# Expert routing in the AdaLN block: contents of the routed rows that are scattered to DRAM and read back per expert block

A Trainium2 kernel in Tile, reviewed for correctness before it was run.

## The reference

~~~python
import numpy as np
import jax
import jax.numpy as jnp
def _softmax(x, axis=-1):
    return jax.nn.softmax(x, axis=axis)
def _gelu(x):
    return jax.nn.gelu(x, approximate=True)
def _silu(x):
    return jax.nn.silu(x)
def _sigmoid(x):
    return jax.nn.sigmoid(x)
def _layernorm(x, axis=-1, eps=1e-05):
    m = jnp.mean(x, axis=axis, keepdims=True)
    v = jnp.var(x, axis=axis, keepdims=True)
    return (x - m) / jnp.sqrt(v + eps)
def _scatter_add(tgt, idx, src, axis=0):
    return tgt.at[idx].add(src)
def _segment_sum(src, seg, n):
    return jax.ops.segment_sum(src, seg, n)
kernel_name = 'mk_adaln_d1_jaxref_r4_f38356'
def setup_inputs(seed: int=0):
    np.random.seed(seed)
    _w = jnp.asarray
    def _L0_attn_setup():
        import jax, jax.numpy as jnp
        import numpy as np
        HEADS = 16
        DIM_HEAD = 64
        SCALE = DIM_HEAD ** (-0.5)
        key = jax.random.key(seed)
        k1, k2, k3 = jax.random.split(key, 3)
        B, N, D = (4, 1024, 256)
        inner = HEADS * DIM_HEAD
        x = jax.random.normal(k1, (B, N, D), dtype=jnp.float32)
        w_qkv = jax.random.normal(k2, (D, 3 * inner), dtype=jnp.float32) * D ** (-0.5)
        w_out = jax.random.normal(k3, (inner, D), dtype=jnp.float32) * inner ** (-0.5)
        b_out = jnp.zeros((D,), dtype=jnp.float32)
        return {'x': x, 'w_qkv': w_qkv, 'w_out': w_out, 'b_out': b_out}
    _L0_attn_in = _L0_attn_setup()
    def _L0_ffn_setup():
        import jax, jax.numpy as jnp
        import numpy as np
        B, S, F, E, K = (4, 256, 256, 8, 2)
        H = 4 * F
        key = jax.random.key(seed)
        ks = jax.random.split(key, 7)
        def xavier(k, shape):
            fan_in, fan_out = (shape[-2], shape[-1])
            scale = jnp.sqrt(6.0 / (fan_in + fan_out))
            return jax.random.uniform(k, shape, jnp.float32, -scale, scale)
        return {'x': jax.random.normal(ks[0], (B, S, F), jnp.float32), 'Wg': xavier(ks[1], (F, E)), 'bg': jnp.zeros((E,), jnp.float32), 'W1': xavier(ks[2], (E, F, H)), 'b1': jnp.zeros((E, H), jnp.float32), 'W2': xavier(ks[3], (E, H, F)), 'b2': jnp.zeros((E, F), jnp.float32)}
    _L0_ffn_in = _L0_ffn_setup()
    _L0_c = _w((lambda *s: np.random.randn(*s).astype(np.float32) * 0.05)(1, 256))
    _L0_wmod = _w((lambda *s: np.random.randn(*s).astype(np.float32) * 0.05)(256, 6 * 256) * 256 ** (-0.5))
    _d = {'L0_attn_x': _L0_attn_in['x'], 'L0_attn_w_qkv': _L0_attn_in['w_qkv'], 'L0_attn_w_out': _L0_attn_in['w_out'], 'L0_attn_b_out': _L0_attn_in['b_out'], 'L0_ffn_Wg': _L0_ffn_in['Wg'], 'L0_ffn_bg': _L0_ffn_in['bg'], 'L0_ffn_W1': _L0_ffn_in['W1'], 'L0_ffn_b1': _L0_ffn_in['b1'], 'L0_ffn_W2': _L0_ffn_in['W2'], 'L0_ffn_b2': _L0_ffn_in['b2'], 'L0_c': _L0_c, 'L0_wmod': _L0_wmod}
    _x0 = _d['L0_attn_x']
    _d['L0_attn_x'] = jax.random.normal(jax.random.fold_in(jax.random.key(seed), 1), (1, 4096, 256), dtype=_x0.dtype)
    del _x0
    return _d
def reference(L0_attn_x, L0_attn_w_qkv, L0_attn_w_out, L0_attn_b_out, L0_ffn_Wg, L0_ffn_bg, L0_ffn_W1, L0_ffn_b1, L0_ffn_W2, L0_ffn_b2, L0_c, L0_wmod):
    def _L0_attn_ref(x, w_qkv, w_out, b_out):
        import jax, jax.numpy as jnp
        import numpy as np
        HEADS = 16
        DIM_HEAD = 64
        SCALE = DIM_HEAD ** (-0.5)
        B, N, D = x.shape
        inner = HEADS * DIM_HEAD
        qkv = x @ w_qkv
        q, k, v = jnp.split(qkv, 3, axis=-1)
        def to_heads(t):
            return t.reshape(B, N, HEADS, DIM_HEAD).transpose(0, 2, 1, 3)
        q, k, v = (to_heads(q), to_heads(k), to_heads(v))
        q = jax.nn.softmax(q * SCALE, axis=-1)
        k = jax.nn.softmax(k, axis=-2)
        context = jnp.einsum('bhnd,bhne->bhde', q, k)
        out = jnp.einsum('bhde,bhnd->bhne', context, v)
        out = out.transpose(0, 2, 1, 3).reshape(B, N, inner)
        return out @ w_out + b_out
    def _L0_ffn_ref(x, Wg, bg, W1, b1, W2, b2):
        import jax, jax.numpy as jnp
        import numpy as np
        B, S, F, E, K = (4, 256, 256, 8, 2)
        H = 4 * F
        gate_probs = jax.nn.softmax(x @ Wg + bg, axis=-1)
        k = K
        _, top_idx = jax.lax.top_k(gate_probs, k)
        expert_mask = jax.nn.one_hot(top_idx, gate_probs.shape[-1], dtype=gate_probs.dtype).sum(-2)
        selected = gate_probs * expert_mask
        selected = selected / (selected.sum(-1, keepdims=True) + 1e-08)
        h = jax.nn.gelu(jnp.einsum('bsf,efh->bseh', x, W1) + b1)
        expert_out = jnp.einsum('bseh,ehf->bsef', h, W2) + b2[None, None]
        return jnp.einsum('bsef,bse->bsf', expert_out, selected)
    x = L0_attn_x
    mod = (_silu(L0_c) @ L0_wmod).reshape(L0_c.shape[0], 6, 1, -1)
    sa, ca, ga, sb, cb, gb = (mod[:, 0], mod[:, 1], mod[:, 2], mod[:, 3], mod[:, 4], mod[:, 5])
    ga = (2 * (ga >= 0) - 1) * jnp.maximum(jnp.abs(ga), 0.25)
    gb = (2 * (gb >= 0) - 1) * jnp.maximum(jnp.abs(gb), 0.25)
    h = _layernorm(x, axis=-1) * (1 + ca) + sa
    x = x + ga * _L0_attn_ref(h, L0_attn_w_qkv, L0_attn_w_out, L0_attn_b_out)
    h = _layernorm(x, axis=-1) * (1 + cb) + sb
    x = x + gb * _L0_ffn_ref(h, L0_ffn_Wg, L0_ffn_bg, L0_ffn_W1, L0_ffn_b1, L0_ffn_W2, L0_ffn_b2)
    return x
_drawn_inputs = setup_inputs
def setup_inputs(seed=0):
    import zlib
    import numpy as np
    out = dict(_drawn_inputs(seed))
    spreads = {'L0_attn_b_out': (0.0, 0.32),
     'L0_ffn_bg': (0.0, 0.504),
     'L0_ffn_b1': (0.0, 0.512),
     'L0_ffn_b2': (0.0, 0.417)}
    factors = {}
    for name, (base, spread) in spreads.items():
        noise = np.random.default_rng([zlib.crc32(name.encode()), seed]).standard_normal(out[name].shape)
        drawn = base * np.exp(spread * noise) if base else spread * noise
        out[name] = jnp.asarray(drawn.astype(out[name].dtype))
    for name, factor in factors.items():
        out[name] = (out[name] * factor).astype(out[name].dtype)
    return out
~~~

## The kernel before

This version read memory that it had not written, or went out of bounds:

~~~text
RuntimeError: Attempt to read data for sbuf tensor row_2354 (id: 274) accessed memory that's potentially conflicting with
  - wqk_138 (line 135, id: 40)
~~~

~~~python
from contextlib import ExitStack
import concourse.bass as bass
import concourse.tile as tile
from concourse import mybir
from concourse.masks import make_identity
from concourse._compat import with_exitstack
from concourse.ap import dram_disjoint_views
from concourse.bass import IndirectOffsetOnAxis, ds
FP = mybir.dt.float32
I32 = mybir.dt.int32
ENG = mybir.EngineType
AF = mybir.ActivationFunctionType
ALU = mybir.AluOpType
AX = mybir.AxisListType
P = 128
EPS = 1e-5
HEADS = 16
DH = 64
TPC = 4
BLK = 256
BT = BLK // P
@with_exitstack
def adaln_block_kernel(
    ctx: ExitStack,
    tc: tile.TileContext,
    x: bass.AP,
    w_qkv: bass.AP,
    w_out: bass.AP,
    b_out: bass.AP,
    wg: bass.AP,
    bg: bass.AP,
    w1: bass.AP,
    b1: bass.AP,
    w2: bass.AP,
    b2: bass.AP,
    c: bass.AP,
    wmod: bass.AP,
    out: bass.AP,
):
    nc = tc.nc
    _, N, D = x.shape
    INNER = HEADS * DH
    E, _, H = w1.shape
    KB = D // P
    HB = H // P
    PAIRS = HEADS // 2
    CH = TPC * P
    NCH = N // CH
    NT = N // P
    CT = 2
    PPB = 3
    CW = P + 1
    SCALE = DH ** (-0.5)
    NB = 2 * N // BLK + E - 1
    ROW = D + E + 8
    NOWHERE = 1 << 20
    xv = x[0].rearrange("(c p t) d -> c p t d", p=P, t=TPC)
    ov = out[0].rearrange("(c p t) d -> c p t d", p=P, t=TPC)
    const = ctx.enter_context(tc.tile_pool(name="const", bufs=1))
    small = ctx.enter_context(tc.tile_pool(name="small", bufs=4))
    ps_a = ctx.enter_context(tc.tile_pool(name="ps_a", bufs=5, space=bass.MemoryType.PSUM))
    ps_b = ctx.enter_context(tc.tile_pool(name="ps_b", bufs=3, space=bass.MemoryType.PSUM))
    ident = const.tile([P, P], FP, tag="ident", name="ident")
    make_identity(nc, ident)
    ones = const.tile([P, P], FP, tag="ones", name="ones")
    nc.gpsimd.memset(ones, 1.0)
    rank = const.tile([P, 1, E], FP, tag="rank", name="rank")
    for e in range(E):
        nc.gpsimd.memset(rank[:, :, e : e + 1], float(E - e))
    xs = [const.tile([P, TPC, D], FP, tag=f"x{i}", name=f"x{i}") for i in range(NCH)]
    hT = [const.tile([P, KB, CH], FP, tag=f"hT{i}", name=f"hT{i}") for i in range(NCH)]
    mv = const.tile([P, NT, 2], FP, tag="mv", name="mv")
    rstd = const.tile([P, NT], FP, tag="rstd", name="rstd")
    mod_sb = const.tile([P, 4, KB], FP, tag="mod_sb", name="mod_sb")
    ga_bc = const.tile([P, D], FP, tag="ga_bc", name="ga_bc")
    gb_bc = const.tile([P, D], FP, tag="gb_bc", name="gb_bc")
    gab = const.tile([1, D], FP, tag="gab", name="gab")
    b2g = const.tile([E, D], FP, tag="b2g", name="b2g")
    b1T = const.tile([P, E * HB], FP, tag="b1T", name="b1T")
    wg_sb = const.tile([P, KB, E], FP, tag="wg_sb", name="wg_sb")
    bg_bc = const.tile([P, 1, E], FP, tag="bg_bc", name="bg_bc")
    routed = tc.dram_tile([E * N, ROW], FP, name="routed")
    b1_d = tc.dram_tile([E, P, HB], FP, name="b1_d")
    b2_d = tc.dram_tile([E, D], FP, name="b2_d")
    before = const.tile([P, P], FP, tag="before", name="before")
    nc.gpsimd.memset(before, 1.0)
    nc.gpsimd.affine_select(
        before, before, pattern=[[1, P]], compare_op=ALU.is_gt, fill=0.0, base=0, channel_multiplier=-1
    )
    token = const.tile([P, NCH, TPC], I32, tag="token", name="token")
    nc.gpsimd.iota(token, pattern=[[CH, NCH], [1, TPC]], base=0, channel_multiplier=TPC)
    ints = const.tile([P, NB + BT + E], I32, tag="ints", name="ints")
    nc.gpsimd.iota(ints[:, :NB], pattern=[[1, NB]], base=0, channel_multiplier=0)
    nc.gpsimd.iota(ints[:, NB : NB + BT], pattern=[[P, BT]], base=0, channel_multiplier=1)
    nc.gpsimd.iota(ints[:, NB + BT :], pattern=[[1, E]], base=0, channel_multiplier=0)
    nums = const.tile([P, NB + BT + E], FP, tag="nums", name="nums")
    nc.vector.tensor_copy(nums, ints)
    blk_no, slot_no, exp_no = nums[:, :NB], nums[:, NB : NB + BT], nums[:, NB + BT :]
    region = const.tile([P, 1, E], FP, tag="region", name="region")
    nc.vector.tensor_scalar(region[:, 0, :], exp_no, float(N), None, ALU.mult)
    for i in range(NCH):
        nc.sync.dma_start(xs[i], xv[i])
    def transpose_chunk(src, i: int, col_scale: int, col_shift: int):
        for kb in range(KB):
            pt = ps_b.tile([P, CH], FP, tag="b", name="pt")
            for t in range(TPC):
                nc.tensor.transpose(
                    pt[:, t * P : (t + 1) * P], src[:, t, kb * P : (kb + 1) * P], ident
                )
            nc.scalar.activation(
                hT[i][:, kb, :],
                pt,
                AF.Identity,
                bias=mod_sb[:, col_shift, kb : kb + 1],
                scale=mod_sb[:, col_scale, kb : kb + 1],
            )
    def stats(i: int, t: int):
        st = small.tile([P, 6], FP, tag="st", name="st")
        nc.vector.bn_stats(st, xs[i][:, t, :])
        nc.vector.bn_aggr(mv[:, i * TPC + t, :], st)
    def finish_stats():
        nc.vector.tensor_scalar(rstd, mv[:, :, 1], EPS, None, ALU.add)
        nc.scalar.activation(rstd, rstd, AF.Sqrt)
        nc.vector.reciprocal(rstd, rstd)
    def normalise(pool, i: int):
        xn = pool.tile([P, TPC, D], FP, tag="xn", name="xn")
        for t in range(TPC):
            n = i * TPC + t
            nc.vector.tensor_scalar(
                xn[:, t, :], xs[i][:, t, :], mv[:, n, 0:1], rstd[:, n : n + 1],
                ALU.subtract, ALU.mult,
            )
        return xn
    with tc.tile_pool(name="attn", bufs=1) as attn:
        wqk = attn.tile([P, KB, 2 * INNER], FP, tag="wqk", name="wqk")
        wvT = attn.tile([P, PAIRS, D], FP, tag="wvT", name="wvT")
        wo = attn.tile([P, PAIRS, D], FP, tag="wo", name="wo")
        weff = attn.tile([P, KB, D], FP, tag="weff", name="weff")
        ctx_acc = attn.tile([P, PAIRS, CW], FP, tag="ctx_acc", name="ctx_acc")
        with tc.tile_pool(name="setup", bufs=1) as setup:
            c_row = setup.tile([KB, P], FP, tag="c_row", name="c_row")
            wm = setup.tile([P, KB, 6 * D], FP, tag="wm", name="wm")
            wv = setup.tile([P, KB, INNER], FP, tag="wv", name="wv")
            b1_rows = setup.tile([E * HB, P], FP, tag="b1_rows", name="b1_rows")
            bo_row = setup.tile([1, D], FP, tag="bo_row", name="bo_row")
            b2_rows = setup.tile([E, D], FP, tag="b2_rows", name="b2_rows")
            qkv_v = w_qkv.rearrange("(kb p) f -> p kb f", p=P)
            nc.scalar.dma_start(c_row, c[0].rearrange("(kb p) -> kb p", p=P))
            nc.scalar.dma_start(wm, wmod.rearrange("(kb p) f -> p kb f", p=P))
            nc.scalar.dma_start(wqk[:, :, INNER:], qkv_v[:, :, INNER : 2 * INNER])
            nc.scalar.dma_start(wqk[:, :, :INNER], qkv_v[:, :, :INNER])
            nc.scalar.dma_start(wv, qkv_v[:, :, 2 * INNER :])
            nc.gpsimd.dma_start(bo_row, b_out.rearrange("(o f) -> o f", o=1))
            nc.gpsimd.dma_start(b1_rows, b1.rearrange("e (hb p) -> (e hb) p", p=P))
            nc.gpsimd.dma_start(b2_rows, b2)
            nc.gpsimd.dma_start(wg_sb, wg.rearrange("(kb p) e -> p kb e", p=P))
            nc.gpsimd.dma_start(bg_bc, bg.rearrange("(o e) -> o e", o=1).partition_broadcast(P))
            nc.gpsimd.dma_start(wo, w_out.rearrange("(q p) f -> p q f", p=P))
            pc = ps_a.tile([P, KB], FP, tag="a", name="pc")
            nc.tensor.transpose(pc, c_row, ident[:KB, :KB])
            cT = setup.tile([P, KB], FP, tag="cT", name="cT")
            nc.vector.tensor_copy(cT, pc)
            sig = setup.tile([P, KB], FP, tag="sig", name="sig")
            nc.scalar.activation(sig, cT, AF.Exp, scale=-1.0)
            nc.vector.tensor_scalar(sig, sig, 1.0, None, ALU.add)
            nc.vector.reciprocal(sig, sig)
            sc = setup.tile([P, KB], FP, tag="sc", name="sc")
            nc.vector.tensor_tensor(sc, cT, sig, ALU.mult)
            sc_bc = setup.tile([P, KB, P], FP, tag="sc_bc", name="sc_bc")
            for kb in range(KB):
                nc.vector.tensor_scalar(sc_bc[:, kb, :], ones, sc[:, kb : kb + 1], None, ALU.mult)
            pm = ps_a.tile([P, 4, KB], FP, tag="a", name="pm")
            for j, m in enumerate((0, 1, 3, 4)):
                for fb in range(KB):
                    for kb in range(KB):
                        nc.tensor.matmul(
                            pm[:, j, fb : fb + 1],
                            wm[:, kb, m * D + fb * P : m * D + (fb + 1) * P],
                            sc[:, kb : kb + 1],
                            start=(kb == 0),
                            stop=(kb == KB - 1),
                        )
            nc.vector.tensor_copy(mod_sb, pm)
            for j in (1, 3):
                nc.vector.tensor_scalar(mod_sb[:, j, :], mod_sb[:, j, :], 1.0, None, ALU.add)
            for m, g_bc in ((2, ga_bc), (5, gb_bc)):
                pg = ps_a.tile([P, D], FP, tag="a", name="pg")
                for kb in range(KB):
                    nc.tensor.matmul(
                        pg,
                        sc_bc[:, kb, :],
                        wm[:, kb, m * D : (m + 1) * D],
                        start=(kb == 0),
                        stop=(kb == KB - 1),
                    )
                g = setup.tile([P, D], FP, tag=f"g{m}", name=f"g{m}")
                nc.vector.tensor_copy(g, pg)
                mag = setup.tile([P, D], FP, tag=f"mag{m}", name=f"mag{m}")
                nc.vector.tensor_scalar(mag, g, -1.0, None, ALU.mult)
                nc.vector.tensor_tensor(mag, mag, g, ALU.max)
                nc.vector.tensor_scalar(mag, mag, 0.25, None, ALU.max)
                nc.vector.tensor_scalar(g, g, 0.0, 2.0, ALU.is_ge, ALU.mult)
                nc.vector.tensor_scalar(g, g, -1.0, None, ALU.add)
                nc.vector.tensor_tensor(g_bc, g, mag, ALU.mult)
            nc.vector.tensor_tensor(gab, bo_row, ga_bc[0:1, :], ALU.mult)
            nc.vector.tensor_tensor(b2g, b2_rows, gb_bc[0:E, :], ALU.mult)
            pb = ps_a.tile([P, E * HB], FP, tag="a", name="pb")
            nc.tensor.transpose(pb, b1_rows, ident[: E * HB, : E * HB])
            nc.vector.tensor_copy(b1T, pb)
            nc.sync.dma_start(
                b1_d.rearrange("e p h -> p e h"), b1T.rearrange("p (e h) -> p e h", e=E)
            )
            nc.sync.dma_start(b2_d, b2g)
            for q in range(0, PAIRS, 2):
                pv = ps_a.tile([P, 2, D], FP, tag="a", name="pv")
                for j in range(2):
                    for kb in range(KB):
                        nc.tensor.transpose(
                            pv[:, j, kb * P : (kb + 1) * P],
                            wv[:, kb, (q + j) * P : (q + j + 1) * P],
                            ident,
                        )
                nc.vector.tensor_copy(wvT[:, q : q + 2, :], pv)
        kmax = attn.tile([P, PAIRS, NCH], FP, tag="kmax", name="kmax")
        nkmax = attn.tile([P, PAIRS], FP, tag="nkmax", name="nkmax")
        nk_bc = attn.tile([P, INNER], FP, tag="nk_bc", name="nk_bc")
        for i in range(NCH):
            for t in range(TPC):
                stats(i, t)
        finish_stats()
        with tc.tile_pool(name="ln1", bufs=2) as ln1:
            for i in range(NCH):
                transpose_chunk(normalise(ln1, i), i, 1, 0)
                for q in range(PAIRS):
                    pk = ps_a.tile([P, CH], FP, tag="a", name="pkT")
                    for kb in range(KB):
                        nc.tensor.matmul(
                            pk,
                            wqk[:, kb, INNER + q * P : INNER + (q + 1) * P],
                            hT[i][:, kb, :],
                            start=(kb == 0),
                            stop=(kb == KB - 1),
                        )
                    nc.vector.tensor_reduce(kmax[:, q, i : i + 1], pk, AX.X, ALU.max)
            nc.vector.tensor_reduce(nkmax, kmax, AX.X, ALU.max, negate=True)
            for half in range(2):
                pn = ps_a.tile([P, 4, P], FP, tag="a", name="pn")
                for j in range(4):
                    q = half * 4 + j
                    diag = ln1.tile([P, P], FP, tag="diag", name="diag")
                    nc.vector.tensor_scalar(diag, ident, nkmax[:, q : q + 1], None, ALU.mult)
                    nc.tensor.matmul(pn[:, j, :], ones, diag, start=True, stop=True)
                nc.vector.tensor_copy(
                    nk_bc[:, half * 512 : (half + 1) * 512], pn.rearrange("p j n -> p (j n)")
                )
        with tc.tile_pool(name="qk", bufs=2 * CT) as qkp:
            for n0 in range(0, NT, CT):
                tiles = []
                for n in range(n0, n0 + CT):
                    i, t = divmod(n, TPC)
                    h_t = hT[i][:, :, t * P : (t + 1) * P]
                    qs = qkp.tile([P, PAIRS, CW], FP, tag="qs", name="qs")
                    ek = qkp.tile([P, INNER], FP, tag="ek", name="ek")
                    nc.gpsimd.memset(qs[:, :, P : P + 1], 1.0)
                    qv = qs[:, :, :P].rearrange("p q (h d) -> p q h d", d=DH)
                    qmax = small.tile([P, PAIRS, 2, 1], FP, tag="qmax", name="qmax")
                    qsum = small.tile([P, PAIRS, 2, 1], FP, tag="qsum", name="qsum")
                    for half in range(2):
                        pq = ps_a.tile([P, 4, 2, DH], FP, tag="a", name="pq")
                        for kb in range(KB):
                            nc.tensor.matmul(
                                pq.rearrange("p q h d -> p (q h d)"),
                                h_t[:, kb, :],
                                wqk[:, kb, half * 512 : (half + 1) * 512],
                                start=(kb == 0),
                                stop=(kb == KB - 1),
                            )
                        qh = slice(half * 4, half * 4 + 4)
                        nc.vector.tensor_reduce(qmax[:, qh, :, :], pq, AX.X, ALU.max)
                        nc.vector.tensor_tensor(
                            qv[:, qh, :, :],
                            pq,
                            qmax[:, qh, :, :].to_broadcast([P, 4, 2, DH]),
                            ALU.subtract,
                        )
                    nc.scalar.activation(qs[:, :, :P], qs[:, :, :P], AF.Exp, scale=SCALE)
                    for half in range(2):
                        pk = ps_a.tile([P, 512], FP, tag="a", name="pk")
                        for kb in range(KB):
                            nc.tensor.matmul(
                                pk,
                                h_t[:, kb, :],
                                wqk[:, kb, INNER + half * 512 : INNER + (half + 1) * 512],
                                start=(kb == 0),
                                stop=(kb == KB - 1),
                            )
                        cols = slice(half * 512, (half + 1) * 512)
                        nc.vector.tensor_tensor(ek[:, cols], pk, nk_bc[:, cols], ALU.add)
                    nc.scalar.activation(ek, ek, AF.Exp)
                    nc.vector.tensor_reduce(qsum, qv, AX.X, ALU.add)
                    nc.vector.reciprocal(qsum, qsum)
                    nc.gpsimd.tensor_tensor(
                        qv, qv, qsum.to_broadcast([P, PAIRS, 2, DH]), ALU.mult
                    )
                    tiles.append((qs, ek))
                for q0 in range(0, PAIRS, PPB):
                    nq = min(PPB, PAIRS - q0)
                    pctx = ps_b.tile([P, PPB, CW], FP, tag="b", name="pctx")
                    for j in range(nq):
                        q = q0 + j
                        for k, (qs, ek) in enumerate(tiles):
                            nc.tensor.matmul(
                                pctx[:, j, :],
                                ek[:, q * P : (q + 1) * P],
                                qs[:, q, :],
                                start=(k == 0),
                                stop=(k == CT - 1),
                            )
                    acc = ctx_acc[:, q0 : q0 + nq, :]
                    if n0 == 0:
                        nc.vector.tensor_copy(acc, pctx[:, :nq, :])
                    else:
                        nc.vector.tensor_tensor(acc, acc, pctx[:, :nq, :], ALU.add)
        with tc.tile_pool(name="fold", bufs=1) as fold:
            zr = fold.tile([P, PAIRS, 1], FP, tag="zr", name="zr")
            ctxn = fold.tile([P, PAIRS, P], FP, tag="ctxn", name="ctxn")
            m_sb = fold.tile([P, PAIRS, D], FP, tag="m_sb", name="m_sb")
            nc.vector.reciprocal(zr, ctx_acc[:, :, P : P + 1])
            nc.gpsimd.memset(ctxn, 0.0)
            for hh in range(2):
                r = slice(hh * DH, (hh + 1) * DH)
                nc.vector.tensor_tensor(
                    ctxn[r, :, r], ctx_acc[r, :, r], zr[r].to_broadcast([DH, PAIRS, DH]), ALU.mult
                )
            for q in range(0, PAIRS, 2):
                pm2 = ps_a.tile([P, 2, D], FP, tag="a", name="pm2")
                for j in range(2):
                    nc.tensor.matmul(
                        pm2[:, j, :], ctxn[:, q + j, :], wo[:, q + j, :], start=True, stop=True
                    )
                nc.vector.tensor_copy(m_sb[:, q : q + 2, :], pm2)
            for kb in range(KB):
                pw = ps_a.tile([P, D], FP, tag="a", name="pw")
                for q in range(PAIRS):
                    nc.tensor.matmul(
                        pw,
                        wvT[:, q, kb * P : (kb + 1) * P],
                        m_sb[:, q, :],
                        start=(q == 0),
                        stop=(q == PAIRS - 1),
                    )
                nc.vector.tensor_tensor(weff[:, kb, :], pw, ga_bc, ALU.mult)
        for i in range(NCH):
            for t in range(TPC):
                po = ps_a.tile([P, D], FP, tag="a", name="po")
                for kb in range(KB):
                    nc.tensor.matmul(
                        po,
                        hT[i][:, kb, t * P : (t + 1) * P],
                        weff[:, kb, :],
                        start=(kb == 0),
                        stop=False,
                    )
                nc.tensor.matmul(po, ones[0:1, :], gab, start=False, stop=True)
                nc.vector.tensor_tensor(xs[i][:, t, :], xs[i][:, t, :], po, ALU.add)
                stats(i, t)
            nc.sync.dma_start(ov[i], xs[i])
        finish_stats()
    gate = ctx.enter_context(tc.tile_pool(name="gate", bufs=2))
    table = ctx.enter_context(tc.tile_pool(name="table", bufs=1))
    lists = dram_disjoint_views(routed, 2 * NT)
    seen = table.tile([P, E], FP, tag="seen", name="seen")
    nc.vector.memset(seen, 0.0)
    full = [P, TPC, E]
    def per_token(name):
        return gate.tile([P, TPC, 1], FP, tag=name, name=name)
    def per_expert(name):
        return gate.tile(full, FP, tag=name, name=name)
    def first_greatest(hot, src, name):
        best = per_token(f"{name}_best")
        nc.vector.tensor_reduce(best, src, AX.X, ALU.max)
        nc.vector.tensor_tensor(hot, src, best.to_broadcast(full), ALU.is_equal)
        nc.vector.tensor_tensor(hot, hot, rank.to_broadcast(full), ALU.mult)
        nc.vector.tensor_reduce(best, hot, AX.X, ALU.max)
        nc.vector.tensor_tensor(hot, hot, best.to_broadcast(full), ALU.is_equal)
    for i in range(NCH):
        row = gate.tile([P, TPC, ROW], FP, tag="row", name="row")
        for t in range(TPC):
            n = i * TPC + t
            nc.vector.tensor_scalar(
                row[:, t, :D], xs[i][:, t, :], mv[:, n, 0:1], rstd[:, n : n + 1],
                ALU.subtract, ALU.mult,
            )
        transpose_chunk(row, i, 3, 2)
        pl = ps_b.tile(full, FP, tag="b", name="pl")
        for t in range(TPC):
            for kb in range(KB):
                nc.tensor.matmul(
                    pl[:, t, :],
                    hT[i][:, kb, t * P : (t + 1) * P],
                    wg_sb[:, kb, :],
                    start=(kb == 0),
                    stop=(kb == KB - 1),
                )
        prob = per_expert("prob")
        nc.vector.tensor_tensor(prob, pl, bg_bc.to_broadcast(full), ALU.add)
        top = per_token("top")
        nc.vector.tensor_reduce(top, prob, AX.X, ALU.max)
        nc.vector.tensor_tensor(prob, prob, top.to_broadcast(full), ALU.subtract)
        nc.scalar.activation(prob, prob, AF.Exp)
        tot = per_token("tot")
        nc.vector.tensor_reduce(tot, prob, AX.X, ALU.add)
        nc.vector.reciprocal(tot, tot)
        nc.vector.tensor_tensor(prob, prob, tot.to_broadcast(full), ALU.mult)
        hots = gate.tile([P, 2, TPC, E], FP, tag="hots", name="hots")
        first_greatest(hots[:, 0], prob, "hot1")
        rest = per_expert("rest")
        nc.vector.scalar_tensor_tensor(rest, hots[:, 0], -4.0, prob, ALU.mult, ALU.add)
        first_greatest(hots[:, 1], rest, "hot2")
        both = per_expert("both")
        nc.vector.tensor_tensor(both, hots[:, 0], hots[:, 1], ALU.add)
        sel = row[:, :, D : D + E]
        nc.vector.tensor_tensor(sel, prob, both, ALU.mult)
        nc.vector.tensor_reduce(tot, sel, AX.X, ALU.add)
        nc.vector.tensor_scalar(tot, tot, 1e-8, None, ALU.add)
        nc.vector.reciprocal(tot, tot)
        nc.vector.tensor_tensor(sel, sel, tot.to_broadcast(full), ALU.mult)
        nc.vector.tensor_copy(row[:, :, D + E : D + E + 1].bitcast(I32), token[:, i, :].unsqueeze(2))
        upto = per_expert("upto")
        for t in range(TPC):
            nc.vector.tensor_copy(upto[:, t, :], seen)
            nc.vector.tensor_tensor(seen, seen, both[:, t, :], ALU.add)
        pp = ps_b.tile(full, FP, tag="b", name="pp")
        flat = "p t e -> p (t e)"
        nc.tensor.matmul(
            pp.rearrange(flat), before, both.rearrange(flat), start=True, stop=False
        )
        nc.tensor.matmul(pp.rearrange(flat), ones, upto.rearrange(flat), start=False, stop=True)
        place = per_expert("place")
        nc.vector.tensor_tensor(place, pp, region.to_broadcast(full), ALU.add)
        dest = gate.tile([P, 2, TPC, 1], FP, tag="dest", name="dest")
        for k in range(2):
            nc.vector.tensor_tensor(hots[:, k], hots[:, k], place, ALU.mult)
        nc.vector.tensor_reduce(dest, hots, AX.X, ALU.add)
        dest_i = gate.tile([P, 2, TPC], I32, tag="dest_i", name="dest_i")
        nc.vector.tensor_copy(dest_i, dest[:, :, :, 0])
        for t in range(TPC):
            for k in range(2):
                nc.gpsimd.indirect_dma_start(
                    lists[(i * TPC + t) * 2 + k],
                    IndirectOffsetOnAxis(ap=dest_i[:, k, t : t + 1], axis=0),
                    row[:, t, :],
                    None,
                )
    pn = ps_b.tile([P, E], FP, tag="b", name="pcnt")
    nc.tensor.matmul(pn, ones, seen, start=True, stop=True)
    cnt = table.tile([P, 1, E], FP, tag="cnt", name="cnt")
    nc.vector.tensor_copy(cnt[:, 0, :], pn)
    cnt_i = table.tile([P, E], I32, tag="cnt_i", name="cnt_i")
    nc.vector.tensor_scalar(cnt[:, 0, :], cnt[:, 0, :], float(BLK - 1), None, ALU.add)
    nc.vector.tensor_copy(cnt_i, cnt[:, 0, :])
    nc.vector.tensor_scalar(cnt[:, 0, :], cnt[:, 0, :], float(BLK - 1), None, ALU.subtract)
    nc.vector.tensor_scalar(
        cnt_i, cnt_i, BLK.bit_length() - 1, None, ALU.arith_shift_right
    )
    ends = table.tile([P, 1, E], FP, tag="ends", name="ends")
    starts = table.tile([P, 1, E], FP, tag="starts", name="starts")
    nblk = table.tile([P, E], FP, tag="nblk", name="nblk")
    nc.vector.tensor_copy(nblk, cnt_i)
    nc.vector.tensor_copy(ends[:, 0, :], nblk)
    for e in range(1, E):
        nc.vector.tensor_tensor(
            ends[:, 0, e : e + 1], ends[:, 0, e : e + 1], ends[:, 0, e - 1 : e], ALU.add
        )
    nc.vector.tensor_tensor(starts[:, 0, :], ends[:, 0, :], nblk, ALU.subtract)
    wide = [P, NB, E]
    def wide_tile(name):
        return table.tile(wide, FP, tag=name, name=name)
    jb = blk_no.unsqueeze(2).to_broadcast(wide)
    mine = wide_tile("mine")
    off = wide_tile("off")
    tmp = wide_tile("tmp")
    nc.vector.tensor_tensor(mine, jb, starts.to_broadcast(wide), ALU.is_ge)
    nc.vector.tensor_tensor(tmp, jb, ends.to_broadcast(wide), ALU.is_lt)
    nc.vector.tensor_tensor(mine, mine, tmp, ALU.mult)
    nc.vector.tensor_tensor(off, jb, starts.to_broadcast(wide), ALU.subtract)
    nc.vector.tensor_scalar(off, off, float(BLK), None, ALU.mult)
    info = table.tile([P, 3, NB], FP, tag="info", name="info")
    nc.vector.tensor_tensor(tmp, off, region.to_broadcast(wide), ALU.add)
    nc.vector.tensor_tensor(tmp, tmp, mine, ALU.mult)
    nc.vector.tensor_reduce(info[:, 0, :], tmp, AX.X, ALU.add)
    nc.vector.tensor_tensor(tmp, mine, exp_no.unsqueeze(1).to_broadcast(wide), ALU.mult)
    nc.vector.tensor_reduce(info[:, 1, :], tmp, AX.X, ALU.add)
    nc.vector.tensor_tensor(tmp, cnt.to_broadcast(wide), off, ALU.subtract)
    nc.vector.tensor_tensor(tmp, tmp, mine, ALU.mult)
    nc.vector.tensor_reduce(info[:, 2, :], tmp, AX.X, ALU.add)
    where = table.tile([P, 2, NB], I32, tag="where", name="where")
    nc.vector.tensor_copy(where, info[:, 0:2, :])
    wpool = ctx.enter_context(tc.tile_pool(name="experts", bufs=2))
    bpool = ctx.enter_context(tc.tile_pool(name="block", bufs=2))
    rows_out = out[0]
    w1_v = w1.rearrange("e (kb p) h -> e p kb h", p=P)
    w2_v = w2.rearrange("e (hb p) f -> e p hb f", p=P)
    IN_RANGE = "the table holds rows and experts that exist"
    def load(b: int):
        first = nc.values_load(
            where[0:1, 0, b : b + 1], engines=[ENG.SP], min_val=0, max_val=E * N - BLK,
            skip_runtime_bounds_check_because=IN_RANGE,
        )
        e = nc.values_load(
            where[0:1, 1, b : b + 1], engines=[ENG.SP], min_val=0, max_val=E - 1,
            skip_runtime_bounds_check_because=IN_RANGE,
        )
        xg = bpool.tile([P, BT, ROW], FP, tag="xg", name="xg")
        nc.sync.dma_start(xg, routed[ds(first, BLK), :].rearrange("(j p) w -> p j w", p=P))
        w1_sb = wpool.tile([P, KB, H], FP, tag="w1", name="w1_sb")
        nc.sync.dma_start(w1_sb, w1_v[ds(e, 1)].squeeze(0))
        b1_sb = bpool.tile([P, HB], FP, tag="b1", name="b1_sb")
        nc.sync.dma_start(b1_sb, b1_d[ds(e, 1)].squeeze(0))
        w2_sb = wpool.tile([P, HB, D], FP, tag="w2", name="w2_sb")
        nc.sync.dma_start(w2_sb, w2_v[ds(e, 1)].squeeze(0))
        b2_sb = bpool.tile([P, D], FP, tag="b2", name="b2_sb")
        nc.sync.dma_start(b2_sb, b2_d[ds(e, 1)].squeeze(0).partition_broadcast(P))
        return xg, w1_sb, b1_sb, w2_sb, b2_sb
    def prepare(b: int, xg, w1_sb, b1_sb, w2_sb, b2_sb):
        xT = bpool.tile([P, KB, BLK], FP, tag="xT", name="xT")
        for kb in range(KB):
            pt = ps_b.tile([P, BLK], FP, tag="b", name="ptb")
            for j in range(BT):
                nc.tensor.transpose(
                    pt[:, j * P : (j + 1) * P], xg[:, j, kb * P : (kb + 1) * P], ident
                )
            nc.scalar.activation(
                xT[:, kb, :], pt, AF.Identity,
                bias=mod_sb[:, 2, kb : kb + 1], scale=mod_sb[:, 3, kb : kb + 1],
            )
        held = bpool.tile([P, BT], I32, tag="held", name="held")
        nc.vector.tensor_scalar(held, slot_no, info[:, 2, b : b + 1], None, ALU.is_lt)
        who = bpool.tile([P, BT], I32, tag="who", name="who")
        nc.vector.memset(who, NOWHERE)
        nc.vector.copy_predicated(who, held, xg[:, :, D + E].bitcast(I32))
        g = bpool.tile([P, BT, E], FP, tag="g", name="g")
        nc.vector.tensor_tensor(
            g, xg[:, :, D : D + E], mine[:, b : b + 1, :].to_broadcast([P, BT, E]), ALU.mult
        )
        gs = bpool.tile([P, BT], FP, tag="gs", name="gs")
        nc.vector.tensor_reduce(gs, g, AX.X, ALU.add)
        return xT, who, gs
    def hidden(xT, b1_sb, w1_sb):
        gl = bpool.tile([P, HB, BLK], FP, tag="gl", name="gl")
        for hb in range(HB):
            ph = ps_a.tile([P, BLK], FP, tag="a", name="ph")
            for kb in range(KB):
                nc.tensor.matmul(
                    ph,
                    w1_sb[:, kb, hb * P : (hb + 1) * P],
                    xT[:, kb, :],
                    start=(kb == 0),
                    stop=(kb == KB - 1),
                )
            nc.scalar.activation(
                gl[:, hb, :], ph, AF.Gelu_apprx_tanh, bias=b1_sb[:, hb : hb + 1]
            )
        return gl
    def project(gl, w2_sb, b2_sb, who, gs):
        acc = bpool.tile([P, BT, D], FP, tag="acc", name="acc")
        for j in range(BT):
            nc.gpsimd.indirect_dma_start(
                acc[:, j, :], None, rows_out, IndirectOffsetOnAxis(ap=who[:, j : j + 1], axis=0),
                bounds_check=N - 1, oob_is_err=False,
            )
        for j in range(BT):
            nc.vector.scalar_tensor_tensor(
                acc[:, j, :], b2_sb, gs[:, j : j + 1], acc[:, j, :], ALU.mult, ALU.add
            )
        sent = []
        for j in range(BT):
            py = ps_b.tile([P, D], FP, tag="b", name="py")
            for hb in range(HB):
                nc.tensor.matmul(
                    py,
                    gl[:, hb, j * P : (j + 1) * P],
                    w2_sb[:, hb, :],
                    start=(hb == 0),
                    stop=(hb == HB - 1),
                )
            y = bpool.tile([P, D], FP, tag="y", name="y")
            nc.vector.scalar_tensor_tensor(y, py, gs[:, j : j + 1], gb_bc, ALU.mult, ALU.mult)
            nc.vector.tensor_tensor(acc[:, j, :], acc[:, j, :], y, ALU.add)
            ins = nc.gpsimd.indirect_dma_start(
                rows_out, IndirectOffsetOnAxis(ap=who[:, j : j + 1], axis=0), acc[:, j, :], None,
                bounds_check=N - 1, oob_is_err=False,
            )
            for other in sent:
                tc.declare_no_dep(
                    ins.ins, other.ins, reason="a token is at most once among an expert's rows"
                )
            sent.append(ins)
    pending = None
    nxt = load(0)
    for b in range(NB):
        cur = nxt
        if b + 1 < NB:
            nxt = load(b + 1)
        xT, who, gs = prepare(b, *cur)
        _, w1_sb, b1_sb, w2_sb, b2_sb = cur
        gl = hidden(xT, b1_sb, w1_sb)
        if pending is not None:
            project(*pending)
        pending = (gl, w2_sb, b2_sb, who, gs)
    project(*pending)
_INS = [
    "L0_attn_x", "L0_attn_w_qkv", "L0_attn_w_out", "L0_attn_b_out", "L0_ffn_Wg", "L0_ffn_bg",
    "L0_ffn_W1", "L0_ffn_b1", "L0_ffn_W2", "L0_ffn_b2", "L0_c", "L0_wmod",
]
_OUTS = [((1, 4096, 256), "float32")]
def kernel(**inputs):
    import numpy as _np
    import concourse.bacc as _bacc
    import concourse.tile as _tile
    from concourse import mybir as _mybir
    from concourse.bass_utils import run_bass_kernel_spmd as _run
    nc = _bacc.Bacc("TRN2", target_bir_lowering=False, num_devices=1)
    arrays, args = {}, []
    for name in _INS:
        a = _np.ascontiguousarray(inputs[name])
        arrays[f"in_{name}_dram"] = a
        args.append(nc.dram_tensor(f"in_{name}_dram", a.shape, _mybir.dt.from_np(a.dtype), kind="ExternalInput").ap())
    for i, (shape, dtype) in enumerate(_OUTS):
        dt = _mybir.dt.from_np(_np.dtype(dtype))
        args.append(nc.dram_tensor(f"out_{i}_dram", shape, dt, kind="ExternalOutput").ap())
    with _tile.TileContext(nc) as tc:
        adaln_block_kernel(tc, *args)
    r = _run(nc, [arrays], core_ids=[0])
    got = tuple(r.results[0][f"out_{i}_dram"] for i in range(len(_OUTS)))
    return got[0]
~~~

## The change

Each token's normalised activations, its eight gate weights and its token id are packed into one row of `ROW = D + E + 8` words. The row is scattered to a per-expert region of the DRAM tile `routed`, from which the expert loop loads 256-row blocks. The change fills all eight trailing words of the row with the token id through a broadcast copy. The scatter then sends only bytes that the row tile has written, and the row keeps its padded width.

~~~diff
--- before.py
+++ after.py
@@ -424,9 +424,12 @@
         nc.vector.tensor_reduce(tot, sel, AX.X, ALU.add)
         nc.vector.tensor_scalar(tot, tot, 1e-8, None, ALU.add)
         nc.vector.reciprocal(tot, tot)
         nc.vector.tensor_tensor(sel, sel, tot.to_broadcast(full), ALU.mult)
-        nc.vector.tensor_copy(row[:, :, D + E : D + E + 1].bitcast(I32), token[:, i, :].unsqueeze(2))
+        nc.vector.tensor_copy(
+            row[:, :, D + E :].bitcast(I32),
+            token[:, i, :].unsqueeze(2).to_broadcast([P, TPC, ROW - D - E]),
+        )
         upto = per_expert("upto")
         for t in range(TPC):
             nc.vector.tensor_copy(upto[:, t, :], seen)
             nc.vector.tensor_tensor(seen, seen, both[:, t, :], ALU.add)
~~~

## The check

The check is the build for the chip, then a run in the instruction-level simulator with its race detector on. The run must end, and the outputs must be finite and agree with the reference within bounds. The ways it can end:

A. it passes
B. a data race: two accesses to the same memory (SBUF, PSUM or DRAM) that nothing orders, a PSUM bank conflict among them
C. a semaphore race: a wait that different increments can meet, or an increment or clear that is not ordered with a wait and can change what the wait sees
D. deadlock or hang: instructions wait on each other for ever, whether the build finds the cycle, the simulator stops, or the run times out
E. NaN or inf turns up in an output or on the way
F. wrong values: finite, but they differ from the reference by more than the check allows
G. a read of memory that was never written or still holds another tile's data, or an access out of bounds
H. the build refuses the kernel: no space, an operand or instruction that the hardware rules do not allow, or a check of the builder such as low-precision accumulation
I. the chip stops the program with an error

## The review, before the run

**The changed copy.** `row[:, :, D + E :]` is [128, 4, 8]. The source `token[:, i, :].unsqueeze(2).to_broadcast([P, TPC, ROW - D - E])` is also [128, 4, 8]. Both sides are int32, and token ids are below 4096, so VectorE's fp32 internals keep them exact. Columns 0–255 come from the normalise step, 256–263 from `sel`, and 264–271 from this copy. All 272 words are now written before `row[:, t, :]` is scattered, which closes the reported read.

**Routing arithmetic, safe.**
- `before[p, j]` is 1 for j > p, and `upto` holds the counts of earlier tiles, so `place` is unique within an expert.
- `dest` stays below 32768, exact in fp32.
- The `token` iota (512i + 4p + t) matches `"(c p t) d -> c p t d"`.
- NB = 32 + 7 = 39 covers the worst sum of ceilings.
- `first` is at most 7·4096 + 15·256 = 32512, which equals `E * N - BLK`.
- View indices run 0–63 of the 64 in `lists`.

**Space.** PSUM uses 5 + 3 = 8 banks, and the largest tile is 512 fp32. The change adds no tile.

**Ordering.** The 64 scatters go through `dram_disjoint_views`, and their destinations really are distinct. `load` reads the parent `routed` and must be ordered after every view, which rests on the helper. In `project`, the two scatters of one block carry `declare_no_dep`, and their tokens are distinct. The next block's gather from `rows_out` must still wait for both. These points carry a small race risk.

**Rows of `routed` that nobody writes.** The tile has 32768 rows, and only 2·4096 = 8192 receive a scatter. Nothing initialises the rest. `load` always reads `routed[ds(first, BLK), :]`, 256 full rows. An expert with 1000 tokens has a fourth block with 232 real rows and 24 never written. Expert counts are almost surely not multiples of 256, so several blocks load NaN rows into `xg`.

The code masks them late. `held` and `copy_predicated` protect `who`, and `NOWHERE` suppresses the store. The NaN in `xg[:, j, :D]` still enters `nc.tensor.transpose(..., xg[:, j, kb * P : (kb + 1) * P], ident)` first. The Trainium skill's TensorE page, "Matmul & The Clock Gate", describes a transpose as `in.T @ identity`. The contraction runs over the token partition. If it is evaluated as products, NaN·0 from one dead row poisons all 128 columns of that half block, live tokens included. `xT`, `gl`, `py` and `acc` follow, and the live rows are stored to the output.

If the transpose passes values through, NaN stays in dead columns, and the final output survives. NaN still appears in `xT`, `gl`, `g`, `gs` and `y` on the way.

**The skipped gather.** `acc` has no memset. The gather with `bounds_check=N - 1, oob_is_err=False` skips every row where `who` is `NOWHERE`. `scalar_tensor_tensor` then reads all 128 partitions of `acc[:, j, :]`. Skipped rows hold whatever bytes the slot held before. If ownership follows the bytes actually written, this is the same refusal as before with another tile named. Blocks with no owner skip every row. `project` lags one block, so a block's NaN reaches `prepare` before its `acc` is read.

**Numerics otherwise.** Top-2 tie-breaking follows the lowest index. Gate normalisation, the `gb` folding into `b2_d`, and the tanh GELU match the reference.

**Least trusted place.** The unwritten tail rows of `routed` flowing through the identity transpose in `prepare`. The change initialises the pad columns of real rows, but not the missing rows.

Chances: A 0.31, B 0.05, C 0.01, D 0.02, E 0.37, F 0.03, G 0.18, H 0.02, I 0.01.

Forecast: E

## The result

The version produced NaN or inf.

~~~text
NonfiniteError: routed_111 has 38624 nan elements, 55.46875%
~~~

## The repair

A later version passed the same check. Against the failing version:

~~~diff
--- before.py
+++ after.py
@@ -89,13 +89,16 @@
     )
     token = const.tile([P, NCH, TPC], I32, tag="token", name="token")
     nc.gpsimd.iota(token, pattern=[[CH, NCH], [1, TPC]], base=0, channel_multiplier=TPC)
-    ints = const.tile([P, NB + BT + E], I32, tag="ints", name="ints")
+    PADS = 4
+    pad = const.tile([P, 1, PADS, ROW], FP, tag="pad", name="pad")
+    nc.vector.memset(pad, 0.0)
+    nc.gpsimd.memset(pad[:, 0, :, D + E :].bitcast(I32), NOWHERE)
+    ints = const.tile([P, NB + E], I32, tag="ints", name="ints")
     nc.gpsimd.iota(ints[:, :NB], pattern=[[1, NB]], base=0, channel_multiplier=0)
-    nc.gpsimd.iota(ints[:, NB : NB + BT], pattern=[[P, BT]], base=0, channel_multiplier=1)
-    nc.gpsimd.iota(ints[:, NB + BT :], pattern=[[1, E]], base=0, channel_multiplier=0)
-    nums = const.tile([P, NB + BT + E], FP, tag="nums", name="nums")
+    nc.gpsimd.iota(ints[:, NB :], pattern=[[1, E]], base=0, channel_multiplier=0)
+    nums = const.tile([P, NB + E], FP, tag="nums", name="nums")
     nc.vector.tensor_copy(nums, ints)
-    blk_no, slot_no, exp_no = nums[:, :NB], nums[:, NB : NB + BT], nums[:, NB + BT :]
+    blk_no, exp_no = nums[:, :NB], nums[:, NB:]
     region = const.tile([P, 1, E], FP, tag="region", name="region")
     nc.vector.tensor_scalar(region[:, 0, :], exp_no, float(N), None, ALU.mult)
     for i in range(NCH):
@@ -156,6 +159,11 @@
             nc.gpsimd.dma_start(wg_sb, wg.rearrange("(kb p) e -> p kb e", p=P))
             nc.gpsimd.dma_start(bg_bc, bg.rearrange("(o e) -> o e", o=1).partition_broadcast(P))
             nc.gpsimd.dma_start(wo, w_out.rearrange("(q p) f -> p q f", p=P))
+            pads_v = routed.rearrange("(z g p r) w -> z p g (r w)", p=P, r=PADS, g=4)
+            for z in range(E * N // (4 * P * PADS)):
+                nc.sync.dma_start(
+                    pads_v[z], pad.rearrange("p o r w -> p o (r w)").to_broadcast([P, 4, PADS * ROW])
+                )
             pc = ps_a.tile([P, KB], FP, tag="a", name="pc")
             nc.tensor.transpose(pc, c_row, ident[:KB, :KB])
             cT = setup.tile([P, KB], FP, tag="cT", name="cT")
@@ -488,17 +496,14 @@
     nc.vector.tensor_tensor(mine, mine, tmp, ALU.mult)
     nc.vector.tensor_tensor(off, jb, starts.to_broadcast(wide), ALU.subtract)
     nc.vector.tensor_scalar(off, off, float(BLK), None, ALU.mult)
-    info = table.tile([P, 3, NB], FP, tag="info", name="info")
+    info = table.tile([P, 2, NB], FP, tag="info", name="info")
     nc.vector.tensor_tensor(tmp, off, region.to_broadcast(wide), ALU.add)
     nc.vector.tensor_tensor(tmp, tmp, mine, ALU.mult)
     nc.vector.tensor_reduce(info[:, 0, :], tmp, AX.X, ALU.add)
     nc.vector.tensor_tensor(tmp, mine, exp_no.unsqueeze(1).to_broadcast(wide), ALU.mult)
     nc.vector.tensor_reduce(info[:, 1, :], tmp, AX.X, ALU.add)
-    nc.vector.tensor_tensor(tmp, cnt.to_broadcast(wide), off, ALU.subtract)
-    nc.vector.tensor_tensor(tmp, tmp, mine, ALU.mult)
-    nc.vector.tensor_reduce(info[:, 2, :], tmp, AX.X, ALU.add)
     where = table.tile([P, 2, NB], I32, tag="where", name="where")
-    nc.vector.tensor_copy(where, info[:, 0:2, :])
+    nc.vector.tensor_copy(where, info)
     wpool = ctx.enter_context(tc.tile_pool(name="experts", bufs=2))
     bpool = ctx.enter_context(tc.tile_pool(name="block", bufs=2))
     rows_out = out[0]
@@ -537,11 +542,8 @@
                 xT[:, kb, :], pt, AF.Identity,
                 bias=mod_sb[:, 2, kb : kb + 1], scale=mod_sb[:, 3, kb : kb + 1],
             )
-        held = bpool.tile([P, BT], I32, tag="held", name="held")
-        nc.vector.tensor_scalar(held, slot_no, info[:, 2, b : b + 1], None, ALU.is_lt)
         who = bpool.tile([P, BT], I32, tag="who", name="who")
-        nc.vector.memset(who, NOWHERE)
-        nc.vector.copy_predicated(who, held, xg[:, :, D + E].bitcast(I32))
+        nc.vector.tensor_copy(who, xg[:, :, D + E].bitcast(I32))
         g = bpool.tile([P, BT, E], FP, tag="g", name="g")
         nc.vector.tensor_tensor(
             g, xg[:, :, D : D + E], mine[:, b : b + 1, :].to_broadcast([P, BT, E]), ALU.mult
~~~

## Which parts matter

Each of these was run through the same check:

- only the part of the repair at lines 491 to 491 (from `info = table.tile([P, 3, NB], FP, tag="info", name="info")`) of the failing version: was refused by the build ("IndexError: index 2 for dimension 1 is out of range [0, 2) for [128, 2, 39]. Note bass does not support negative indexing. /   line 636, in kernel: adaln_block_kernel(tc, *args) /   line 499, in adaln_block_kernel: nc.vector.tensor_reduce(info[:, 2, :], tmp, AX.X, ALU.add)")
- only the part of the repair at lines 497 to 501 (from `nc.vector.tensor_tensor(tmp, cnt.to_broadcast(wide), off, ALU.subtract`) of the failing version: was refused by the build ("AssertionError: tensor_copy free size mismatch: AP[0] has 78 elements per partition, AP[1] has 117 elements per partition /   line 633, in kernel: adaln_block_kernel(tc, *args) /   line 498, in adaln_block_kernel: nc.vector.tensor_copy(where, info)")
- only the part of the repair at lines 540 to 544 (from `held = bpool.tile([P, BT], I32, tag="held", name="held")`) of the failing version: produced NaN or inf, as before
- the repair without its part at lines 159 to 159 (from `pc = ps_a.tile([P, KB], FP, tag="a", name="pc")`) of the failing version: produced NaN or inf, as before
- the repair without its part at lines 491 to 491 (from `info = table.tile([P, 3, NB], FP, tag="info", name="info")`) of the failing version: was refused by the build ("AssertionError: tensor_copy free size mismatch: AP[0] has 78 elements per partition, AP[1] has 117 elements per partition /   line 638, in kernel: adaln_block_kernel(tc, *args) /   line 506, in adaln_block_kernel: nc.vector.tensor_copy(where, info)")
- the repair without its part at lines 497 to 501 (from `nc.vector.tensor_tensor(tmp, cnt.to_broadcast(wide), off, ALU.subtract`) of the failing version: was refused by the build ("IndexError: index 2 for dimension 1 is out of range [0, 2) for [128, 2, 39]. Note bass does not support negative indexing. /   line 641, in kernel: adaln_block_kernel(tc, *args) /   line 507, in adaln_block_kernel: nc.vector.tensor_reduce(info[:, 2, :], tmp, AX.X, ALU.add)")

## Why

The fault is that `load` reads rows of `routed` that no instruction ever writes. It was already in the version before the change, which stopped earlier on a read of the tile `row`.

`routed` is allocated as `[E * N, ROW]`, which is 32768 rows of 272 words. Its only writers are the indirect scatters, which send 2·4096 = 8192 token rows. They are packed from the start of each expert's 4096-row region. `load` then reads `routed[ds(first, BLK), :]`, always 256 whole rows, although the last block of an expert is usually only partly filled.

The message fits this exactly. 38624 elements at 55.46875% means 69632 elements were examined, and 256 · 272 = 69632, which is one `load`. 38624 / 272 = 142 whole rows. So the block has 114 rows written in full and 142 rows untouched. The simulator fills unwritten memory with NaN.

With `(j p) w -> p j w`, the missing rows are the last 14 of the half `j = 0` and all 128 of `j = 1`. The tensor named is `routed`, and the size is that of the load. The check therefore objects to the data the DMA reads, before any arithmetic on `xg`.

The masking in `prepare` comes too late. `held`, `memset(who, NOWHERE)` and `copy_predicated` decide which rows of the output are gathered and stored back, not which rows of `routed` are read.

The changed copy is sound. The NaN count is a whole number of rows, which fits pad columns that are finite in each of the 114 written rows of this block, and the repaired version keeps the copy and passes.

The cure is the `pad` tile together with the loop of DMAs over `pads_v`. Each DMA covers 4·128·4 = 2048 rows, and `E * N // (4 * P * PADS)` = 16 trips cover all 32768. Every row then starts with zeros in columns 0–263 and `NOWHERE` in columns 264–271, and the scatters overwrite the live ones. The repair without the part at line 159, which holds these DMAs, produced NaN as before. This removes the unwritten read itself and does not merely silence the check.

The other parts are a simplification that the fill allows. A dead row now carries `NOWHERE` itself, so `who` can be copied straight from the row. `held`, `slot_no` and the third row of `info` then have no use. The part at lines 540–544 alone still produced NaN. The parts at lines 491 and 497–501 belong together: alone, or with one of them left out, the build refuses an index or a size mismatch.

Dropping `held` changes blocks that no expert owns. They have `first` = 0 and read rows of expert 0, whose token ids may be live. `mine` is zero there, so `gs` is zero and `project` writes back the values it gathered.

A smaller repair would be `PADS`, the `pad` tile and its memsets, and the DMA loop, with the old masking kept (not run).

The evidence does not say which expert's block is reported. It also does not settle whether NaN in dead rows would have spread through the transpose to live tokens, because the check stopped first. The ungathered rows of `acc`, which the repair leaves as they were, did not make the repaired version fail.

## On a chip

Nothing shown says what unwritten DRAM holds on a chip. By the code, finite leftovers would stay in dead rows, which `NOWHERE` keeps from being stored. A NaN or inf pattern could reach live tokens only if the transpose, which the Trainium skill's TensorE page gives as `in.T @ identity`, multiplies it by zeros, and no run shows that.

## The review in hindsight

The forecast was right, and the place it trusted least was the one at fault. The deciding step was the count: 32768 rows in the tile, 8192 scattered, and 256 full rows read by every `load`. The remark that "The code masks them late" correctly kept the `held` mask from closing the suspicion.

One step was placed too late. The review said that several blocks load NaN rows into `xg`, but it discussed the damage from the identity transpose onward, with one branch for spreading NaN and one for harmless NaN. The message names `routed` with exactly one load's worth of elements, so the check fired on the load's source, and neither branch was needed.

The second suspicion, a refused read of skipped rows in `acc`, got 0.18 under G. The repaired version keeps those `project` lines unchanged and passes, so that suspicion did not hold under this check.

## What to carry to other kernels

When a scatter packs rows into regions sized for the worst case and a later load reads fixed-size blocks, count rows written against rows read. The tail of a partly filled block needs an initial value before the load. A mask applied after the load did not help here, since the check fired on the loaded bytes. A fix that makes each scattered row complete says nothing about rows that are never scattered.
